# A change to a kernel

A Trainium2 kernel in raw Bass. Each change is traced through the code before it is run; then its result is given, and at the end why.

## The inputs

From the reference program:

~~~python
kernel_name = 'mk_seq_postln_d2_jaxref_r8_0f54eb'
~~~

The reference program's inputs, by name, type and shape:

~~~text
L0_attn_x: float32 [1, 2048, 128]
L0_attn_W_dkv: float32 [128, 32]
L0_attn_W_uk: float32 [32, 512]
L0_attn_W_uv: float32 [32, 512]
L0_attn_W_dq: float32 [128, 64]
L0_attn_W_uq: float32 [64, 512]
L0_attn_W_qr: float32 [64, 256]
L0_attn_W_kr: float32 [128, 32]
L0_attn_W_out: float32 [512, 128]
L0_attn_idx_wq: float32 [128, 256]
L0_attn_idx_wk: float32 [128, 64]
L0_attn_idx_w: float32 [4]
L0_attn_raw_delta: float32 [16]
L0_ffn_w_router: float32 [128, 32]
L0_ffn_w_gate: float32 [32, 128, 128]
L0_ffn_w_up: float32 [32, 128, 128]
L0_ffn_w_down: float32 [32, 128, 128]
L1_attn_gate_W: float32 [1152, 128]
L1_attn_value_W: float32 [128, 128]
L1_attn_gamma: float32 [128]
L1_attn_beta: float32 [128]
L1_ffn_Wg: float32 [8, 128]
L1_ffn_W1: float32 [8, 128, 88]
L1_ffn_W3: float32 [8, 128, 88]
L1_ffn_W2: float32 [8, 88, 128]
L1_ffn_Ws1: float32 [128, 176]
L1_ffn_Ws3: float32 [128, 176]
L1_ffn_Ws2: float32 [176, 128]
~~~

## The kernel

This version passes the check below. Parts that the changes do not touch are left out, as marked.

~~~python
from contextlib import ExitStack
import numpy as np
import concourse.bass as bass
from concourse import mybir
F32 = mybir.dt.float32
U32 = mybir.dt.uint32
ALU = mybir.AluOpType
ACT = mybir.ActivationFunctionType
P = 128
L = 2048
D = 128
NT = L // P
CKV, CQ = 32, 64
NH, DH, DR = 8, 64, 32
HALF = DR // 2
NIH = 4
KTS, LW = 96, 64
# ... lines 18 to 20 left out
QB = 16
NB = P // QB
GPB = 4
NG = NB * GPB
WIN = QB + LW
NS = P + WIN
# ... lines 27 to 38 left out
CH = 512
NCH = L // CH
TPC = CH // P
LN_EPS = 1e-5
SUM_EPS = 1e-20
def keys_of(t):
    return P if t == 0 else P * t + LW
def chunks_of(t):
    return -(-keys_of(t) // CH)
def chunk_base(t):
# ... lines 49 to 54 stand in the diff
    for t in range(NT):
        nxt = chunks_of(t + 1) if t + 1 < NT else 0
        at = [TOP_STEPS if t == 0 else (c + 1) * TOP_STEPS // (nxt + 1) for c in range(nxt)]
        for k in range(TOP_STEPS):
            items.append(("top", t, k))
            items += [("sum", t + 1, c) for c in range(nxt) if at[c] == k + 1]
# ... lines 61 to 67 stand in the diff
        plan, done_at, n, left = {}, {}, N0 + 2, 0.0
        for item in items:
            m = chunk_base(item[1]) + item[2]
            first = N0
            if item[0] == "sum" and m >= 1:
# ... lines 73 to 79 stand in the diff
            left -= cost(item)
        return plan, done_at, n
    level = 2.0
    while lay(level)[2] > INDEX_END:
        level += 0.02
    plan, done_at, _ = lay(level)
    pairs = {}
    for t in range(NT):
        for c in range(chunks_of(t)):
            m = chunk_base(t) + c
            last = done_at[m] - 2
            first = max(last - 1, done_at[m - 2] if m >= 2 else N0, done_at[m - 1] - 2 if m >= 1 else N0)
            for u, n in ((0, first), (1, last)):
                pairs.setdefault(n, []).append((t, 2 * c + u))
    for t in range(1, NT):
        ready = max(n for n, its in plan.items() if ("top", t, TOP_STEPS - 1) in its)
        assert ready < NB * (t - 1) or t <= 2, (t, ready)
    return pairs, plan
C_ID = 0
C_MASK = C_ID + P
C_MASK0 = C_MASK + NS
C_IM = C_MASK0 + NS
C_IM0 = C_IM + P
C_TRI = C_IM0 + P
C_IOTA = C_TRI + P
# ... lines 105 to 107 left out
C_EPS = C_ONES + P
C_PI = C_EPS + 1
C_N = C_PI + 1
def shape_constants():
# ... lines 112 to 119 left out
    first = np.broadcast_to(w[None, :] < LW, (P, WIN))
    for base, loc in ((C_MASK, local), (C_MASK0, first)):
        c[:, base:base + P] = np.where(sel, 0, BIG)
        c[:, base + P:base + NS] = np.where(loc, 0, BIG)
# ... lines 124 to 144 left out
def program(nc, dram, out):
    with ExitStack() as ctx:
        def sb(name, shape, dt=F32):
            return ctx.enter_context(nc.sbuf_tensor(name, shape, dt))
        def sem(name):
            return ctx.enter_context(nc.semaphore(name))
# ... lines 151 to 156 left out
        ident = cst[:, C_ID:C_ID + P]
# ... lines 158 to 176 left out
        w_i = sb("w_i", [P, NIH])
# ... lines 178 to 184 left out
        G = sb("G", [P, 2, NG, P])
# ... lines 186 to 189 left out
        R = sb("R", [P, 2, NIH, CH])
        SC = sb("SC", [P, 2, L])
        top = sb("top", [P, 4, 8])
        QF = sb("QF", [P, NH, P])
        qe = sb("qe", [P, NH, 2, HALF])
        qmu = sb("qmu", [P, NH, 2, HALF])
        qt = sb("qt", [P, 4, NH * 2, HALF])
        Q = sb("Q", [P, 2, P, NH])
        KT = sb("KT", [P, 2, GPB, P])
        S = sb("S", [P, 2, NS])
        PR = sb("PR", [P, 3, 2 * P])
        PT = sb("PT", [P, 2, 2 * P])
        V = sb("V", [WIN, 2, NB, CKV])
        ot_region = sb("ot_region", [P, 2 * NB * QB * NH])
        OT = ot_region[0:CKV, :].rearrange("p (a b q h) -> p a b q h", a=2, b=NB, q=QB)
        nmin = sb("nmin", [P, 2])
        psumr = sb("psumr", [P, 4])
        rinv = sb("rinv", [P, 2])
        xa = sb("xa", [P, D])
# ... lines 209 to 234 left out
        psK = ctx.enter_context(nc.psum_tensor("psK", [P, CH], F32))
        psX = ctx.enter_context(nc.psum_tensor("psX", [P, CH], F32))
        psS = [ctx.enter_context(nc.psum_tensor(f"psS{i}", [P, CH], F32)) for i in range(2)]
        psP = ctx.enter_context(nc.psum_tensor("psP", [P, CH], F32))
        psI = [ctx.enter_context(nc.psum_tensor(f"psI{i}", [P, CH], F32)) for i in range(2)]
        psM = ctx.enter_context(nc.psum_tensor("psM", [P, CH], F32))
# ... lines 241 to 247 stand in the diff
        s_we = [sem(f"s_we{i}") for i in range(2)]
        s_sct = [sem(f"s_sct{i}") for i in range(4)]
        s_g = [[sem(f"s_g{i}_{b}") for b in range(NB)] for i in range(2)]
        CHUNKS = L // CH
        index_pairs, index_steps = index_plan()
# ... lines 253 to 261 left out
        with nc.Block() as block:
            @block.sync
            def _(sp):
# ... lines 265 to 273 left out
                sp.dma_start(w_i[:, :], dram["idx_w"]).then_inc(s["ld_w"], 16)
# ... lines 275 to 295 left out
                for t in range(NT):
                    if t >= 2:
                        sp.wait_ge(s["pv"], NB * (t - 1))
# ... lines 299 to 307 left out
                sp.wait_ge(s["i_relu"], 4 * chunk_base(NT))
# ... lines 309 to 316 left out
                sp.wait_ge(s["q_mm"], NT)
# ... lines 318 to 326 left out
            def _(pool):
# ... lines 328 to 330 left out
                pool.memset(PR[:, :, NS:], 0.0).then_inc(s["zeroed"], 1)
# ... lines 332 to 334 left out
                for t in range(NT):
                    pool.wait_ge(s["idx_ready"], t + 1)
# ... lines 337 to 339 left out
                    for g in range(NG):
                        b = g // GPB
                        if t >= 2 and g % GPB == 0:
                            pool.wait_ge(s["pv"], NB * (t - 2) + b + 1)
# ... lines 344 to 356 left out
            def _(pe):
# ... lines 358 to 369 left out
                for h in range(2):
                    for i in range(8):
                        t = 8 * h + i
                        mm = pe.matmul([psS[0], psM][h][:, 64 * i:64 * i + 64], xT[:, P * t:P * (t + 1)], w_kv[:, :],
                                       start=True, stop=True, skip_group_check=True)
                    mm.then_inc(s["kv_mm"], 1)
                pe.wait_ge(s["ld_late"], 16 * 8)
                for h in range(NH):
                    mm = pe.matmul(psP[0:CQ, CKV * h:CKV * (h + 1)], w_uqT[:, h, :], w_ukT[:, h, :],
                                   start=True, stop=True, skip_group_check=True)
                mm.then_inc(s["w_mm"], 1)
                for j in range(2):
                    pe.wait_ge(s["w_cp"], 1 + j)
                    for h in range(4):
                        mm = pe.matmul(psP[0:CKV, D * h:D * (h + 1)], w_uvT[:, 4 * j + h, :], w_out[:, 4 * j + h, :],
                                       start=True, stop=True, skip_group_check=True)
                    mm.then_inc(s["w_mm"], 1)
                def index_pair(t, u):
                    c, pair = u // 2, u % 2
# ... lines 389 to 392 left out
                    else:
                        pe.wait_ge(s["i_relu"], 2 * m)
                    for i in range(2):
                        lhs = qiT[64 * i:64 * i + 64, pair, P * t:P * (t + 1)]
                        pe.matmul(psI[i][:, 0:w], lhs, kiT[64 * i:64 * i + 64, CH * c:CH * c + w],
                                  start=True, stop=True).then_inc(s["i_mm"], 1)
                def q_project(t):
                    if t == 0:
                        pe.wait_ge(s["w_cp"], 3)
                        pe.wait_ge(s["kproj_cp"], 4 * CHUNKS)
                        pe.wait_ge(s["lat_row"], 4)
                        pe.wait_ge(s["mu"], 4)
                    if t >= 1:
                        pe.wait_ge(s["q_cp"], 2 * t)
                    pe.matmul(psM[:, :], cqT[:, P * t:P * (t + 1)], w_q[:, :], start=True,
                              stop=True).then_inc(s["q_mm"], 1)
                def q_transpose(t, j):
                    if j == 0:
                        pe.wait_ge(s["q_chain"], 10 * (t + 1))
                        pe.wait_ge(s["qf_a"], 3 * (t + 1))
                    else:
                        pe.wait_ge(s["q_cp"], 2 * t + 1)
                    for h in range(4):
                        mm = pe.transpose(psM[:, P * h:P * (h + 1)], QF[:, 4 * j + h, :], ident)
                    mm.then_inc(s["q_t"], 1)
                def front(n):
# ... lines 419 to 424 left out
                    for j in range(GPB):
                        mm = pe.transpose(psK[:, P * j:P * (j + 1)], G[:, t % 2, GPB * b + j, :], ident)
                    mm.then_inc(s["k_t"], 1)
                def scores(n):
                    t, b = divmod(n, NB)
                    pe.wait_ge(s["k_ev"], n + 1)
                    pe.wait_ge(s["q_cp"], 2 * t + 2)
# ... lines 432 to 439 left out
                    pe.matmul(ps[:, P:NS], qb, klocT[:, w0:w0 + WIN],
                              start=True, stop=True, skip_group_check=True).then_inc(s["s_mm"], 1)
                def p_transpose(n):
                    pe.wait_ge(s["p_nrm"], n + 1)
                    if n >= 1:
                        pe.wait_ge(s["p_cp"], n)
                    if n >= 2:
                        pe.wait_ge(s["o_cp"], n - 1)
                    for i in range(2):
                        mm = pe.transpose(psP[:, P * i:P * (i + 1)], PR[:, n % 3, P * i:P * (i + 1)], ident)
                    mm.then_inc(s["p_t"], 1)
                def weighted(n):
                    t, b = divmod(n, NB)
                    pe.wait_ge(s["p_cp"], n + 1)
                    pe.wait_ge(s["v_ld"], 16 * (5 + t))
                    if n >= 1:
                        pe.wait_ge(s["o_cp"], n)
                    o = psP[0:CKV, 2 * P:3 * P]
                    pe.matmul(o, V[:, t % 2, b, :], PT[0:WIN, n % 2, P:2 * P], start=True, stop=False,
                              skip_group_check=True)
                    for j in range(GPB):
                        mm = pe.matmul(o[:, 32 * j:32 * j + 32], G[:, t % 2, GPB * b + j, 3 * DR:],
                                       PT[:, n % 2, 32 * j:32 * j + 32], start=False, stop=(j == GPB - 1),
                                       skip_group_check=True)
                    mm.then_inc(s["pv"], 1)
                def out_project(t):
                    pe.wait_ge(s["o_cp"], NB * (t + 1))
                    if t >= 1:
                        pe.wait_ge(s["rte"], t)
                    for h in range(NH):
                        mm = pe.matmul(PX, OT[:, t % 2, :, :, h].rearrange("p b q -> p (b q)"), w_vo[:, h, :],
                                       start=(h == 0), stop=(h == NH - 1), skip_group_check=True)
                    mm.then_inc(s["y_mm"], 1)
                def x1_transpose(t):
                    pe.wait_ge(s["x1_n"], t + 1)
                    pe.transpose(PX, x1[:, t % 4, :], ident).then_inc(s["x1_t"], 1)
# ... lines 476 to 479 left out
                def cumulate(t):
                    pe.wait_ge(s["rt"], 5 * t + 4)
                    pe.matmul(PX[:, E0:2 * E0], cst[:, C_TRI:C_TRI + P], onehot[:, :], start=True, stop=False,
                              skip_group_check=True)
                    pe.matmul(PX[:, E0:2 * E0], ones, ohsum[:, :], start=False, stop=True,
                              skip_group_check=True).then_inc(s["cum_mm"], 1)
                for n in range(N0, N1):
                    st, b = divmod(n, NB)
                    if 0 <= n - 6 < NT * NB:
                        p_transpose(n - 6)
                    if 0 <= n - 7 < NT * NB:
                        weighted(n - 7)
                    if 0 <= n < NT * NB:
                        front(n)
                    if 0 <= n - 2 < NT * NB:
                        scores(n - 2)
                    if n == -NB:
                        for i in range(NT // 4):
                            if i == 0:
# ... lines 499 to 502 left out
                                pe.wait_ge(s["lT_cp"], i - 1)
                            for j in range(4):
                                pe.transpose([psK, psP][i % 2][:, P * j:P * (j + 1)], lrow[:, 4 * i + j, :],
                                             ident).then_inc(s["lT"], 1)
                    for t, u in index_pairs.get(n, ()):
                        index_pair(t, u)
                    if 0 <= st + 1 < NT:
                        if b == 0:
                            q_project(st + 1)
                        if b == 4:
                            q_transpose(st + 1, 0)
                        if b == 5:
                            q_transpose(st + 1, 1)
                    if 0 <= st - 1 < NT and b == 7:
                        out_project(st - 1)
                    if 0 <= st - 2 < NT:
                        if b == 2:
                            x1_transpose(st - 2)
                        if b == 3:
                            router(st - 2)
                        if b == 5:
                            cumulate(st - 2)
            @block.scalar
            def _(act):
                act.wait_ge(s["ld_raw"], 16)
                act.activation(dlt[:, 0, :], raw[:, :], ACT.Exp, scale=-1.0).then_inc(s["rope_a"], 1)
                act.wait_ge(s["rope"], 3)
                act.activation(dlt[:, 3, :], dlt[:, 2, :], ACT.Sin).then_inc(s["rope_a"], 1)
                act.activation(dlt[:, 4, :], dlt[:, 2, :], ACT.Sin, scale=0.5).then_inc(s["rope_a"], 1)
# ... lines 532 to 534 left out
                for c in range(CHUNKS):
                    for dst, rows in ((kiT[:, :], P), (qiT[:, 0, :], P), (qiT[:, 1, :], P), (cqT[:, :], CQ)):
                        act.wait_ge(s["kproj"], n + 1)
                        to, src = dst[:, CH * c:CH * (c + 1)], banks[n % 4][0:rows, :]
# ... lines 539 to 541 left out
                        act.activation(to, src, ACT.Copy).then_inc(s["kproj_cp"], 1)
                        n += 1
                act.wait_ge(s["mu"], 2)
                for h in range(2):
                    src = [psS[0], psM][h][:, :].rearrange("p (t d) -> p t d", d=64)[:, :, DR:]
                    for dst in (grow, lrow):
                        act.activation(dst[:, 8 * h:8 * h + 8, 3 * DR:], src, ACT.Copy).then_inc(s["lat_row"], 1)
                for h in range(2):
                    act.wait_ge(s["mu"], h + 1)
                    m = kmu[:, 8 * h:8 * h + 8, :]
                    act.activation(m, m, ACT.Exp).then_inc(s["key_l"], 1)
                    act.wait_ge(s["key_l"], 2 * h + 1)
                    act.activation(m, m, ACT.Ln, bias=1.0).then_inc(s["key_l"], 1)
                act.wait_ge(s["w_mm"], 1)
                act.activation(w_q[:, 0:NH * CKV], psP[0:CQ, 0:NH * CKV], ACT.Copy).then_inc(s["w_cp"], 1)
                for j in range(2):
                    act.wait_ge(s["w_mm"], 2 + j)
                    act.activation(w_vo[:, 4 * j:4 * j + 4, :].rearrange("p h d -> p (h d)"), psP[0:CKV, :],
                                   ACT.Copy).then_inc(s["w_cp"], 1)
                def relu_pair(t, u):
                    c, pair = u // 2, u % 2
# ... lines 563 to 573 stand in the diff
                        act.wait_ge(s["q_t"], 2 * t)
                    act.activation(QF[:, :, 3 * DR:], psM[:, 0:NH * CKV].rearrange("p (h d) -> p h d", h=NH),
                                   ACT.Copy, scale=-SCALE).then_inc(s["qf_a"], 1)
                    act.activation(qe[:, :, :, :], qe[:, :, :, :], ACT.Exp).then_inc(s["q_e"], 1)
                    act.wait_ge(s["q_e"], 2 * t + 1)
                    act.activation(qe[:, :, :, :], qe[:, :, :, :], ACT.Ln, bias=1.0).then_inc(s["q_e"], 1)
                def q_copies(t):
                    act.wait_ge(s["q_chain"], 10 * t + 6)
                    act.activation(QF[:, :, DR:DR + HALF], QF[:, :, HALF:DR], ACT.Copy).then_inc(s["qf_a"], 1)
                    act.activation(QF[:, :, DR + HALF:2 * DR], QF[:, :, 0:HALF], ACT.Copy,
                                   scale=-1.0).then_inc(s["qf_a"], 1)
                def q_evac(t, j):
                    act.wait_ge(s["q_t"], 2 * t + j + 1)
                    if t >= 2 and j == 0:
                        act.wait_ge(s["s_mm"], NB * (t - 1))
                    act.activation(Q[:, t % 2, :, 4 * j:4 * j + 4].rearrange("p q h -> p h q"),
                                   psM[:, :].rearrange("p (h q) -> p h q", h=4), ACT.Copy).then_inc(s["q_cp"], 1)
                def exps(n):
                    act.wait_ge(s["s_min"], n + 1)
                    if n == 0:
                        act.wait_ge(s["zeroed"], 5)
                    if n >= 3:
# ... lines 596 to 601 stand in the diff
                        act.wait_ge(s["s_mm"], n - 1)
                    act.activation(KT[:, n % 2, :, :].rearrange("p g i -> p (g i)"), psK[:, :],
                                   ACT.Copy).then_inc(s["k_ev"], 1)
                def p_copy(n):
                    act.wait_ge(s["p_t"], n + 1)
                    if n >= 1:
                        act.wait_ge(s["pv"], n)
                    act.activation(PT[:, n % 2, :], psP[:, 0:2 * P], ACT.Copy).then_inc(s["p_cp"], 1)
                def o_copy(n):
                    t, b = divmod(n, NB)
                    act.wait_ge(s["pv"], n + 1)
                    if b == 0 and t >= 2:
                        act.wait_ge(s["y_mm"], t - 1)
                    act.activation(OT[:, t % 2, b, :, :].rearrange("p q h -> p (q h)"), psP[0:CKV, 2 * P:3 * P],
                                   ACT.Copy).then_inc(s["o_cp"], 1)
                def norm_scale(t):
                    act.wait_ge(s["bn"], 2 * t + 2)
                    act.activation(lnv[:, 0, 0:1], mv[:, 0, 1:2], ACT.Ln,
                                   bias=cst[:, C_EPS:C_EPS + 1]).then_inc(s["ln_a"], 1)
                    act.wait_ge(s["ln_a"], 2 * t + 1)
                    act.activation(lnv[:, 1, 0:1], lnv[:, 0, 0:1], ACT.Exp, scale=-0.5).then_inc(s["ln_a"], 1)
                def x1_copy(t):
                    act.wait_ge(s["x1_n"], t + 1)
                    act.activation(xr[:, t, :], x1[:, t % 4, :], ACT.Copy, scale=2.0).then_inc(s["x1d"], 1)
                    act.wait_ge(s["x1_t"], t + 1)
                    act.activation(x1T[:, :], PX, ACT.Copy).then_inc(s["x1_cp"], 1)
                def gate_exp(t):
                    act.wait_ge(s["rt"], 5 * t + 1)
                    act.activation(rex[:, :], rlog[:, :], ACT.Exp, bias=rsm[:, 0:1],
                                   accum_out=rsm[:, 1:2]).then_inc(s["lg_e"], 1)
                for n in range(N0, N1):
                    st, b = divmod(n, NB)
                    if 0 <= n - 1 < NT * NB:
                        k_copy(n - 1)
                    if 0 <= n - 6 < NT * NB:
                        p_copy(n - 6)
                    if 0 <= n - 7 < NT * NB:
                        o_copy(n - 7)
                    for t, u in index_pairs.get(n - 1, ()):
# ... lines 641 to 646 stand in the diff
                            act.activation(klocT[:, PAD + CH * i:PAD + CH * (i + 1)], [psK, psP][i % 2][:, :],
                                           ACT.Copy).then_inc(s["lT_cp"], 1)
                    if 0 <= st + 1 < NT:
                        if b == 1:
                            q_softplus(st + 1)
                        if b == 3:
                            q_copies(st + 1)
                        if b == 5:
                            q_evac(st + 1, 0)
                        if b == 6:
                            q_evac(st + 1, 1)
                    if 0 <= st - 2 < NT:
                        if b == 0:
                            norm_scale(st - 2)
                        if b == 3:
                            x1_copy(st - 2)
                        if b == 5:
                            gate_exp(st - 2)
            @block.vector
            def _(dve):
                rope = [0]
                def link(ins):
                    rope[0] += 1
                    ins.then_inc(s["rope"], 1)
                    dve.wait_ge(s["rope"], rope[0])
# ... lines 672 to 674 left out
                link(dve.tensor_scalar(dlt[:, 2, :], dlt[:, 1, :], float(-2 * np.pi), float(np.pi),
                                       ALU.mult, ALU.add))
                dve.wait_ge(s["rope_a"], 3)
                link(dve.tensor_tensor(dlt[:, 5, :], dlt[:, 4, :], dlt[:, 4, :], ALU.mult))
                link(dve.tensor_scalar(dlt[:, 6, :], dlt[:, 5, :], 2.0, -1.0, ALU.mult, ALU.add))
                link(dve.tensor_scalar(dlt[:, 7, :], dlt[:, 3, :], -1.0, None, ALU.mult))
# ... lines 681 to 684 left out
                for k, (a, b, op) in enumerate(((cr, sr, ALU.subtract), (sr, cr, ALU.add))):
                    link(dve.tensor_tensor(rtmp[:, 0, 0:2, :], a, cd, ALU.mult))
                    link(dve.tensor_tensor(rtmp[:, 1, 0:2, :], b, sd, ALU.mult))
# ... lines 688 to 690 left out
                for k in range(3):
                    c, sn = tab[:, 2 * k, :, :], tab[:, 2 * k + 1, :, :]
                    for dst, a, b, op in ((2 * k, c, sn, ALU.subtract), (2 * k + 1, sn, c, ALU.add)):
                        link(dve.tensor_tensor(rtmp[:, 0, :, :], a, cdr, ALU.mult))
                        link(dve.tensor_tensor(rtmp[:, 1, :, :], b, sdr, ALU.mult))
                        link(dve.tensor_tensor(rot[:, dst, :, :], rtmp[:, 0, :, :], rtmp[:, 1, :, :], op))
                link(dve.tensor_scalar(rot[:, 0:4, :, :].rearrange("p a t f -> p (a t f)"),
                                       rot[:, 0:4, :, :].rearrange("p a t f -> p (a t f)"), -SCALE, None, ALU.mult))
# ... lines 699 to 713 left out
                for i, (a, b, op) in enumerate(((m1, m2, ALU.subtract), (m2, m1, ALU.add))):
                    link(dve.tensor_tensor(rtmp[:, 0, :, :], a, ck, ALU.mult))
                    link(dve.tensor_tensor(rtmp[:, 1, :, :], b, sk, ALU.mult))
                    dve.tensor_tensor(lrow[:, :, 2 * DR + HALF * i:2 * DR + HALF * (i + 1)], rtmp[:, 0, :, :],
                                      rtmp[:, 1, :, :], op).then_inc(s["lrot"], 1)
                    dve.wait_ge(s["lrot"], i + 1)
                def combine(t, c):
# ... lines 721 to 736 stand in the diff
                    dve.tensor_tensor(dst, dst, cst[:, m:m + P], ALU.add).then_inc(s["im"], 1)
                def topk_step(t, k):
                    r, what = divmod(k, 3)
                    a = SC[:, t % 2, 0:keys_of(t)]
                    if k == 0:
                        dve.wait_ge(s["im"], t + 1)
                    if k > 0:
                        dve.wait_ge(s["topk"], 12 * t + k)
                    if k == 11:
                        dve.transpose(idx[:, t, :], idxf[:, :]).then_inc(s["topk"], 1)
                        dve.wait_ge(s["topk"], 12 * t + 12)
                        dve.sem_inc(s["idx_ready"], 1)
# ... lines 749 to 755 left out
                    ins.then_inc(s["topk"], 1)
                def q_min(t):
                    dve.wait_ge(s["q_mm"], t + 1)
                    if t >= 1:
                        dve.wait_ge(s["q_chain"], 10 * t)
                    dve.tensor_scalar(qe[:, :, :, :], psM[:, NH * CKV:].rearrange("p (h k f) -> p h k f", h=NH, k=2),
                                      30.0, None, ALU.min).then_inc(s["q_chain"], 1)
                def q_rotate(t, part):
                    base = 10 * t
                    if part == 0:
                        dve.wait_ge(s["q_e"], 2 * t + 2)
                        dve.wait_ge(s["qf_a"], 3 * t + 1)
                        dve.tensor_tensor(qmu[:, :, :, :], qe[:, :, :, :],
                                          psM[:, NH * CKV:].rearrange("p (h k f) -> p h k f", h=NH, k=2),
                                          ALU.max).then_inc(s["q_chain"], 1)
                        dve.wait_ge(s["q_chain"], base + 2)
                    mu2d = qmu[:, :, :, :].rearrange("p h k f -> p (h k) f")
                    for k in (2 * part, 2 * part + 1):
                        dve.tensor_tensor(qt[:, k, :, :], mu2d,
                                          rot[:, k:k + 1, t, :].to_broadcast([P, NH * 2, HALF]),
                                          ALU.mult).then_inc(s["q_chain"], 1)
                    dve.wait_ge(s["q_chain"], base + (4 if part == 0 else 8))
# ... lines 778 to 780 left out
                    if t >= 1:
                        dve.wait_ge(s["q_t"], 2 * t)
                    dve.tensor_tensor(QF[:, :, o:o + HALF], tc[:, :, 0, :], ts[:, :, 1, :],
                                      ALU.subtract).then_inc(s["q_chain"], 1)
                    dve.tensor_tensor(QF[:, :, o + HALF:o + DR], ts[:, :, 0, :], tc[:, :, 1, :],
                                      ALU.add).then_inc(s["q_chain"], 1)
                def g_rotate(n):
                    t, b = divmod(n, NB)
                    dve.wait_ge(s_g[t % 2][b], 64 * (t // 2 + 1))
                    g = G[:, t % 2, GPB * b:GPB * (b + 1), 0:2 * DR]
                    dve.tensor_tensor(g, g, rank_tab[:, :, :, :].rearrange("p a k f -> p (a k f)")[:, None, :]
                                      .to_broadcast([P, GPB, 2 * DR]), ALU.mult).then_inc(s["g_rot"], 1)
                def s_minimum(n):
                    t, b = divmod(n, NB)
                    dve.wait_ge(s["s_mm"], n + 1)
                    if n >= 2:
                        dve.wait_ge(s["p_exp"], n - 1)
                    m = C_MASK0 if t == 0 and b < 4 else C_MASK
# ... lines 799 to 810 stand in the diff
                    dve.wait_ge(s["y_add"], t + 1)
                    dve.bn_stats(out=stats[:, 0, :], in_=xa[:, :]).then_inc(s["bn"], 1)
                    dve.wait_ge(s["bn"], 2 * t + 1)
                    dve.bn_aggr(out=mv[:, 0, :], in_=stats[:, 0, :]).then_inc(s["bn"], 1)
                def normalize(t):
# ... lines 816 to 820 left out
                    dve.tensor_scalar(x1[:, t % 4, :], xa[:, :], mv[:, 0, 0:1], lnv[:, 1, 0:1], ALU.subtract,
                                      ALU.mult).then_inc(s["x1_n"], 1)
                def route(t):
# ... lines 824 to 830 left out
                    dve.tensor_scalar(rsm[:, 0:1], r8[:, 0:1], -1.0, None, ALU.mult).then_inc(s["rt"], 1)
# ... lines 832 to 837 left out
                def place(t):
                    dve.wait_ge(s["cum_mm"], t + 1)
                    dve.tensor_tensor(ohsum[:, :], ohsum[:, :], onehot[:, :], ALU.add).then_inc(s["rt"], 1)
                    dve.tensor_tensor_reduce(out=rjunk[:, :], in0=PX[:, E0:2 * E0], in1=onehot[:, :], scale=1.0,
                                             scalar=0.0, op0=ALU.mult, op1=ALU.add,
# ... lines 843 to 847 left out
                    dve.scalar_tensor_tensor(out=rsm[:, 6:7], in0=rsm[:, 2:3], scalar=float(C0), in1=rsm[:, 3:4],
                                             op0=ALU.mult, op1=ALU.add).then_inc(s["rt_a"], 1)
                    dve.wait_ge(s["rt_a"], 4 * t + 4)
                    dve.tensor_tensor(gm[:, t:t + 1], rsm[:, 5:6], rsm[:, 4:5], ALU.mult).then_inc(s["plc"], 1)
                    dve.tensor_scalar(rsm[:, 7:8], rsm[:, 4:5], -2.0 * NSLOT, 2.0 * NSLOT - 1.0, ALU.mult,
# ... lines 853 to 857 left out
                                      ALU.add).then_inc(s["slots_ready"], 1)
                for n in range(N0, N1):
                    st, b = divmod(n, NB)
                    if 0 <= n + 1 < NT * NB:
                        g_rotate(n + 1)
# ... lines 863 to 869 stand in the diff
                        if b == 2:
                            q_rotate(st + 1, 0)
                        if b == 3:
                            q_rotate(st + 1, 1)
                    if 0 <= st - 2 < NT:
                        if b == 0:
                            add_and_stats(st - 2)
                        if b == 1:
                            normalize(st - 2)
                        if b == 4:
                            route(st - 2)
                        if b == 6:
                            place(st - 2)
                    for kind, t, i in index_steps.get(n, ()):
                        if kind == "sum":
                            combine(t, i)
                            if i == chunks_of(t) - 1:
                                index_mask(t)
                        else:
# ... lines 889 to 891 left out
        for region, view, parts in (
                ("G", flat, (("x2", NT * D), ("x2T", L), ("vT", L + 2 * ROLL), ("acc", CH), ("tmp", CH), ("mvs", 64))),
                ("R", R[:, :, :, :].rearrange("p a h n -> p (a h n)"), (("yg", NT * D), ("sig", 4 * CH))),
                ("SC", SC[:, :, :].rearrange("p a n -> p (a n)"),
                 (("xb", 2 * EG * D), ("xbT", 2 * EG * C0), ("hid", EG * C0), ("sil", EG * C0), ("yb", 2 * EG * D))),
                ("Q", Q[:, :, :, :].rearrange("p a q h -> p (a q h)"), (("x3", 2 * CH), ("x3T", 2 * CH))),
                ("OT", ot_region[:, :], (("sl", 2 * CH), ("hd", 2 * CH))),
                ("KT", KT[:, :, :, :].rearrange("p a g n -> p (a g n)"), (("n1", CH), ("s2", CH))),
                ("QF", QF[:, :, :].rearrange("p h n -> p (h n)"), (("accf", CH), ("res", CH))),
                ("PT", PT[:, :, :].rearrange("p a n -> p (a n)"), (("tmpP", CH),)),
                ("PR", PR[:, :, :].rearrange("p a n -> p (a n)"), (("accP", CH),))):
# ... lines 903 to 906 left out
            assert at <= view.shape[1], (region, at)
# ... lines 908 to 911 left out
def second_part(nc, dram, out, ctx, sem, m, k):
    cst, ident, xr, gm, w_ex, s_we = k["cst"], k["ident"], k["xr"], k["gm"], k["w_ex"], k["s_we"]
# ... lines 914 to 934 left out
    def sb(name, shape, dt=F32):
        return ctx.enter_context(nc.sbuf_tensor(name, shape, dt))
# ... lines 937 to 963 left out
    with nc.Block() as block:
# ... lines 965 to 981 left out
        def _(pool):
# ... lines 983 to 1006 left out
            for j in range(-1, NCH):
                if j + 1 < NCH:
                    c = j + 1
                    for i, g in enumerate(POOL_GATES):
# ... lines 1011 to 1014 left out
                        if i == 0:
                            if c >= 1:
                                pool.wait_ge(s["acc_done"], c)
                            pool.tensor_tensor(accP, v, sig[:, n % 4, :], ALU.mult).then_inc(s["prodP"], 1)
                        else:
                            pool.wait_ge(s["prodP"], base + 2 * i - 1)
                            pool.tensor_tensor(tmpP, v, sig[:, n % 4, :], ALU.mult).then_inc(s["prodP"], 1)
# ... lines 1022 to 1030 left out
        def _(pe):
            def expert_front(g):
# ... lines 1033 to 1035 left out
                for e in range(EG):
                    mm = pe.transpose(bank[g % 2][:, C0 * e:C0 * (e + 1)], xb[0:C0, g % 2, e, :], ident[0:C0, 0:C0])
                mm.then_inc(s["xbt"], 1)
# ... lines 1039 to 1042 left out
                for e in range(EG):
                    mm = pe.matmul(bank[2][:, C0 * e:C0 * (e + 1)], w_ex[:, g % 2, 0, e, :],
                                   xbT[:, g % 2, C0 * e:C0 * (e + 1)], start=True, stop=True, skip_group_check=True)
                mm.then_inc(s["gate"], 1)
                if g >= 1:
                    pe.wait_ge(s["hid"], g)
                for e in range(EG):
                    mm = pe.matmul(bank[3][:, C0 * e:C0 * (e + 1)], w_ex[:, g % 2, 1, e, :],
                                   xbT[:, g % 2, C0 * e:C0 * (e + 1)], start=True, stop=True, skip_group_check=True)
                mm.then_inc(s["up"], 1)
            def expert_down(g):
# ... lines 1054 to 1056 left out
                for e in range(EG):
                    mm = pe.matmul(bank[4 + g % 2][0:C0, D * e:D * (e + 1)], hid[:, C0 * e:C0 * (e + 1)],
                                   w_ex[:, g % 2, 2, e, :], start=True, stop=True, skip_group_check=True)
                mm.then_inc(s["y_mm"], 1)
# ... lines 1061 to 1063 left out
            for c in range(NCH):
# ... lines 1065 to 1067 left out
                for t in range(TPC):
                    mm = pe.transpose(bank[c % 2][:, P * t:P * (t + 1)], x2[:, TPC * c + t, :], ident)
                mm.then_inc(s["x2_t"], 1)
# ... lines 1071 to 1086 left out
            def mixed_transpose(c):
                pe.wait_ge(s["acc_done"], c + 1)
                pe.wait_ge(s["sig"], NGATE * (c + 1))
                for t in range(TPC):
                    mm = pe.transpose(bank[0][:, P * t:P * (t + 1)], acc[:, P * t:P * (t + 1)], ident)
                mm.then_inc(s["o_t"], 1)
            def x3_transpose(c):
                pe.wait_ge(s["lnc"], 10 * (c + 1))
                for t in range(TPC):
                    mm = pe.transpose(bank[0][:, P * t:P * (t + 1)], x3[:, c % 2, t, :], ident)
                mm.then_inc(s["x3_t"], 1)
            def route_logits(c):
                pe.wait_ge(s["x3_cp"], c + 1)
                for t in range(TPC):
                    mm = pe.matmul(bank[1][:, E1 * t:E1 * (t + 1)], x3T[:, c % 2, P * t:P * (t + 1)], w_g8,
                                   start=True, stop=True, skip_group_check=True)
                mm.then_inc(s["lg_mm"], 1)
# ... lines 1104 to 1115 left out
            def ffn_down(c, i):
# ... lines 1117 to 1122 left out
                for t in range(TPC):
                    for p in parts:
                        mm = pe.matmul(bank[6 + m_ % 2][:, D * t:D * (t + 1)],
                                       hd[0:H1, (NHC * c + p) % 2, P * t:P * (t + 1)], w_down[:, ORDER[p], :],
                                       start=(p == parts[0]), stop=(p == parts[-1]), skip_group_check=True)
                mm.then_inc(s["d_mm"], 1)
# ... lines 1129 to 1144 left out
        def _(act):
            for g in range(NEG):
# ... lines 1147 to 1153 left out
                act.activation(yb[0:C0, g % 2, :, :].rearrange("p e n -> p (e n)"), bank[4 + g % 2][0:C0, :],
                               ACT.Copy).then_inc(s["y_cp"], 1)
# ... lines 1156 to 1158 left out
            for c in range(NCH):
                act.wait_ge(s["x2_t"], c + 1)
                act.activation(x2T[:, CH * c:CH * (c + 1)], bank[c % 2][:, :], ACT.Copy).then_inc(s["x2_cp"], 1)
            for c in range(NCH):
                act.wait_ge(s["v_mm"], c + 1)
                act.activation(vT[:, ROLL + CH * c:ROLL + CH * (c + 1)], bank[2 + c][:, :],
                               ACT.Copy).then_inc(s["v_cp"], 1)
            act.wait_ge(s["v_cp"], NCH)
            act.activation(vT[:, 0:ROLL], vT[:, L:L + ROLL], ACT.Copy).then_inc(s["wrap"], 1)
            act.activation(vT[:, ROLL + L:], vT[:, ROLL:2 * ROLL], ACT.Copy).then_inc(s["wrap"], 1)
            for j in range(-1, NCH):
# ... lines 1170 to 1185 left out
                if j + 1 < NCH:
                    c = j + 1
                    act.wait_ge(s["rt"], 14 * c + 2)
                    act.activation(lg[:, :, :], lg[:, :, :], ACT.Exp).then_inc(s["lexp"], 1)
        @block.vector
        def _(dve):
            for g in range(NEG):
# ... lines 1193 to 1200 left out
                dve.tensor_tensor(hid, sil, bank[3][:, 0:GC], ALU.mult).then_inc(s["hid"], 1)
            for c in range(NCH):
                dve.wait_ge(s_yg[c], 16 * TPC)
                for i in range(TPC):
                    t = TPC * c + i
                    dve.scalar_tensor_tensor(out=yg[:, t, :], in0=yg[:, t, :], scalar=gm[:, t:t + 1],
                                             in1=xr[:, t, :], op0=ALU.mult, op1=ALU.add).then_inc(s["z"], 1)
# ... lines 1208 to 1217 left out
                for i in range(TPC):
                    t = TPC * c + i
                    dve.tensor_scalar(x2[:, t, :], yg[:, t, :], mv[:, i, 0:1], rstd[:, i:i + 1], ALU.subtract,
                                      ALU.mult).then_inc(s["x2_n"], 1)
# ... lines 1222 to 1447 left out
~~~

## The check

Each version is built for the chip and then run in the instruction-level simulator with its race detector on. The run must end, and the outputs must be finite and agree with the reference within bounds. A version can fail by a data race, a semaphore race, a deadlock, NaN or inf, wrong values, a read of memory that it has not written, or a refusal by the build. The simulator fills memory that was never written with NaN and refuses most reads of bytes that still belong to an earlier tile.

## Change 1, to the kernel above

~~~diff
--- before.py
+++ after.py
@@ -49,6 +49,7 @@
     return sum(chunks_of(u) for u in range(t))
 N0, N1 = -2 * NB, NT * NB + 2 * NB
 INDEX_END = NB * (NT - 2) - 6
+START_ROOM = 0.6
 TOP_STEPS = 12
 def index_plan():
     items = [("sum", 0, c) for c in range(chunks_of(0))]
@@ -61,7 +62,7 @@
     def cost(item):
         kind, t, i = item
         if kind == "sum":
-            return (3 * 1.16 + 0.7) * min(CH, keys_of(t) - CH * i) / 1000 + 0.2
+            return 3 * 1.16 * min(CH, keys_of(t) - CH * i) / 1000 + 0.2
         return (1.04 * keys_of(t) / 1000 + 0.07) if i < TOP_STEPS - 1 else 0.1
     other = (0.7, 0.6, 1.6, 1.3, 0.5, 0.0, 0.7, 0.0)
     def lay(level):
@@ -73,7 +74,10 @@
                 first = done_at[m - 1] + 2 if n >= -6 else done_at[m - 2] + 2 if m >= 2 else N0
             while left <= 0 or n < first:
                 n += 1
-                left = min(left, 0.0) + max(0.0, level - (1.0 if n >= 3 else 0.0) - (other[n % NB] if n >= -NB else 0.0))
+                if n < 0:
+                    left = min(left, 0.0) + START_ROOM
+                else:
+                    left = min(left, 0.0) + max(0.0, level - (1.0 if n >= 3 else 0.0) - other[n % NB])
             plan.setdefault(n, []).append(item)
             if item[0] == "sum":
                 done_at[m] = n
@@ -241,7 +245,7 @@
         PX = psX[:, 0:P]
         names = """ld_cst ld_x ld_w ld_raw ld_late zeroed z_ready zslots kv_mm
             w_mm w_cp kproj kproj_cp lat_row mu_row key_l mu lrot kr_out val_out g_rot lT lT_cp rope rope_a
-            i_mm i_relu comb im topk idx_ready q_mm q_a q_e q_chain qf_a q_t q_cp
+            i_mm i_relu i_first comb im topk idx_ready q_mm q_a q_e q_chain qf_a q_t q_cp
             k_t k_ev s_mm s_min p_exp p_t p_cp pv orec p_nrm o_cp v_ld
             y_mm y_add bn ln_a x1_n x1d x1_t x1_cp lg_mm lg_e rt_a rt cum_mm lg_cp rte plc slots_ready ld_l1""".split()
         s = {n: sem("s_" + n) for n in names}
@@ -563,11 +567,17 @@
                     w = min(CH, keys_of(t) - CH * c)
                     m = 2 * chunk_base(t) + u
                     if m // 2 >= 2:
-                        act.wait_ge(s["comb"], 4 * (m // 2 - 1))
+                        act.wait_ge(s["comb"], 3 * (m // 2 - 1))
                     for i in range(2):
                         act.wait_ge(s["i_mm"], 2 * m + i + 1)
                         act.activation(R[:, (m // 2) % 2, 2 * pair + i, 0:w], psI[i][:, 0:w],
                                        ACT.Relu).then_inc(s["i_relu"], 1)
+                    if pair == 0:
+                        if c == 0 and t >= 2:
+                            act.wait_ge(s["topk"], TOP_STEPS * (t - 1))
+                        act.wait_ge(s["i_relu"], 2 * m + 1)
+                        act.activation(SC[:, t % 2, CH * c:CH * c + w], R[:, (m // 2) % 2, 0, 0:w], ACT.Copy,
+                                       scale=w_i[:, 0:1]).then_inc(s["i_first"], 1)
                 def q_softplus(t):
                     act.wait_ge(s["q_chain"], 10 * t + 1)
                     if t >= 1:
@@ -596,6 +606,10 @@
                         act.wait_ge(s["p_t"], n - 2)
                     act.activation(PR[:, n % 3, 0:NS], S[:, n % 2, :], ACT.Exp, bias=nmin[:, n % 2:n % 2 + 1],
                                    scale=-1.0, accum_out=psumr[:, n % 4:n % 4 + 1]).then_inc(s["p_exp"], 1)
+                def p_norm(n):
+                    act.wait_ge(s["orec"], n + 1)
+                    pr = PR[:, n % 3, 0:NS]
+                    act.activation(pr, pr, ACT.Copy, scale=rinv[:, n % 2:n % 2 + 1]).then_inc(s["p_nrm"], 1)
                 def k_copy(n):
                     act.wait_ge(s["k_t"], n + 1)
                     if n >= 2:
@@ -641,6 +655,8 @@
                         relu_pair(t, u)
                     if 0 <= n - 4 < NT * NB:
                         exps(n - 4)
+                    if 0 <= n - 5 < NT * NB:
+                        p_norm(n - 5)
                     if n == -NB:
                         for i in range(NT // 4):
                             act.wait_ge(s["lT"], 4 * i + 4)
@@ -721,16 +737,15 @@
                     w = min(CH, keys_of(t) - CH * c)
                     m = chunk_base(t) + c
                     dst = SC[:, t % 2, CH * c:CH * c + w]
-                    if c == 0 and t >= 2:
-                        dve.wait_ge(s["topk"], 12 * (t - 1))
+                    dve.wait_ge(s["i_first"], m + 1)
                     dve.wait_ge(s["i_relu"], 4 * (m + 1))
-                    dve.tensor_scalar(dst, R[:, m % 2, 0, 0:w], w_i[:, 0:1], None, ALU.mult).then_inc(s["comb"], 1)
                     for h in range(1, NIH):
-                        dve.wait_ge(s["comb"], 4 * m + h)
+                        if h > 1:
+                            dve.wait_ge(s["comb"], 3 * m + h - 1)
                         dve.scalar_tensor_tensor(out=dst, in0=R[:, m % 2, h, 0:w], scalar=w_i[:, h:h + 1], in1=dst,
                                                  op0=ALU.mult, op1=ALU.add).then_inc(s["comb"], 1)
                 def index_mask(t):
-                    dve.wait_ge(s["comb"], 4 * chunk_base(t + 1))
+                    dve.wait_ge(s["comb"], 3 * chunk_base(t + 1))
                     lo = keys_of(t) - P
                     m = C_IM0 if t == 0 else C_IM
                     dst = SC[:, t % 2, lo:lo + P]
@@ -799,12 +814,11 @@
                     dve.tensor_tensor_reduce(out=S[:, n % 2, :], in0=psS[n % 2][:, 0:NS], in1=cst[:, m:m + NS],
                                              scale=1.0, scalar=3.0e38, op0=ALU.add, op1=ALU.min,
                                              accum_out=nmin[:, n % 2:n % 2 + 1]).then_inc(s["s_min"], 1)
-                def p_norm(n):
+                def row_inverse(n):
                     dve.wait_ge(s["p_exp"], n + 1)
+                    if n >= 2:
+                        dve.wait_ge(s["p_nrm"], n - 1)
                     dve.reciprocal(rinv[:, n % 2:n % 2 + 1], psumr[:, n % 4:n % 4 + 1]).then_inc(s["orec"], 1)
-                    dve.wait_ge(s["orec"], n + 1)
-                    pr = PR[:, n % 3, 0:NS]
-                    dve.tensor_scalar(pr, pr, rinv[:, n % 2:n % 2 + 1], None, ALU.mult).then_inc(s["p_nrm"], 1)
                 def add_and_stats(t):
                     dve.wait_ge(s["y_mm"], t + 1)
                     dve.tensor_tensor(xa[:, :], PX, xr[:, t, :], ALU.add).then_inc(s["y_add"], 1)
@@ -863,7 +877,7 @@
                     if 0 <= n - 3 < NT * NB:
                         s_minimum(n - 3)
                     if 0 <= n - 5 < NT * NB:
-                        p_norm(n - 5)
+                        row_inverse(n - 5)
                     if 0 <= st + 1 < NT:
                         if b == 1:
                             q_min(st + 1)
~~~

### Trace

1. Hunks, in order.
   - `START_ROOM = 0.6`: a new constant for the planner.
   - `cost`: a sum loses 0.7 per 1000 keys.
   - `lay`: iterations with n < 0 now give room 0.6.
   - `i_first`: one new semaphore.
   - `relu_pair`: the `comb` factor goes from 4 to 3. ACT writes the first head into SC[:, t % 2], after a wait on `topk` when c == 0 and t >= 2, reading R and w_i.
   - `p_norm`: moved to ACT, on PR and rinv.
   - ACT loop: `p_norm(n - 5)` after `exps(n - 4)`.
   - `combine`: the first multiply is gone, and it waits on `i_first`.
   - `index_mask`: factor 3.
   - `row_inverse`: DVE reciprocal with a wait on `p_nrm`.
   - DVE loop: calls `row_inverse`.

2. Counts of `comb`. Chunk m gives three increments (h = 1, 2, 3). h = 2 waits for 3m+1 and h = 3 for 3m+2. `index_mask` waits for 3*chunk_base(t+1), the total. For ACT, chunk M waits for 3*(M-1), which means chunks 0..M-2 are combined, so R slot M % 2 is free. ACT's own read of R head 0 of chunk M-2 is covered too, since DVE's h = 1 waited for `i_first`. The counts agree.

3. Counts of `i_first` and `i_relu` on ACT. For pair 0, m is even and the first Relu brings `i_relu` to 2m+1, the value awaited before the copy reads R. ScalarE's same-engine read after write is therefore covered by a semaphore. `i_first` gets one increment per chunk, and DVE waits for m+1. Closed.

4. Operands. An ACTIVATE with Copy and a [P,1] pointer scale is a form the Trainium skill's page "ScalarE: Activation LUTs" allows (scale as a `[128,1]` operand). w_i arrives on `ld_w`. ACT's own or inherited wait for it lies in left-out lines, so nothing is decided there.

5. PR and rinv. DVE writes rinv[n % 2] after `p_nrm` >= n-1, so the reader of n-2 is done. ACT `p_norm(n)` waits for `orec` n+1, which followed `p_exp` n+1, so PR is written. PE waits for `p_nrm` n+1. As for order, `p_norm(n-5)` in ACT iteration n needs DVE iteration n, which needs `p_exp` from ACT iteration n-1. That alone has no cycle.

6. The new cross-engine wait: `act.wait_ge(s["topk"], TOP_STEPS * (t - 1))`. It is met when top(t-2, 11) has run. Before, DVE waited for its own earlier step, but now ACT stands still. Question: can ACT reach this wait in an iteration that DVE needs in order to get to top(t-2, 11)?
   - ACT runs pair n in iteration n+1, before `exps`.
   - DVE iteration d runs `row_inverse(d-5)` before its index steps, and that needs `exps(d-5)` from ACT iteration d-1.
   - So there is a cycle when top(t-2,11) sits in DVE iteration d and ACT waits in an iteration <= d-1, with d >= 5.
   - Pair 0 normally runs at done-3, ACT iteration done-2. The cycle closes if d >= done-1.

7. The level. The sum of keys is 128 + 16320 = 16448. Tops: 11*(1.04*16.448 + 0.07*16) + 1.6 = about 202.1. Sums: 3.48*16.448 + 0.2*40 = about 65.2. Total 267.3. Start room is 13*0.6 = 7.8. For n = 0..106 the room is 107L - 73.1 (other) - 104. So L is about 4.1. Rooms: n=0: 3.4, n=1: 3.5, n=2: 2.5, n=3: 1.8, n=4: 2.6, n=5: 3.1, n=6: 2.4. Cumulative: 7.8 before n=0, then 11.2, 14.7, 17.2, 19.0, 21.6, 24.7, 27.1.

8. The early plan by hand, with cumulative cost before each item:
   - sum(0,0) at n=-13, sum(1,0) at -9, sum(2,0) at 5.47, n=-4.
   - top(1,11) at 8.13, n=0; sum(3,0) at 10.64, n=0.
   - top(2,11) at 14.42, n=1; sum(4,0) at 16.66, n=2.
   - sum(4,1) at 20.79, n=4 (its first is 2+2).
   - top(3,11) at 22.82, n=5.
   - four steps of top(4), 0.669 each; sum(5,0) at 25.59, n=6 (its first is 4+2).

9. Tiles 3 and 4 against the wait.
   - Tile 3: done is 0, pair 0 at -3, ACT iteration -2 waits for DVE iteration 0. There DVE has no `row_inverse`, and its earlier sums had their relus. It passes.
   - Tile 4: done is 2, pair 0 at -1, ACT iteration 0 waits for DVE iteration 1. DVE needs only `q_min(1)`, from PE `q_project(1)` at n=0. PE's second pair needs `i_relu`, whose increments come before ACT's new wait. It passes.

10. Tile 5. m = chunk_base(5) = 6, done_at[6] = 6, last = 4, first = max(3, done_at[4] = 2, done_at[5]-2 = 2) = 3. `relu_pair(5, 0)` runs in ACT iteration 4 and waits for `topk` >= 48. The 48th increment is the transpose of top(3,11), in DVE iteration 5. Before its index steps DVE iteration 5 runs `row_inverse(0)`, which waits for `p_exp` >= 1. That is `exps(0)`, called as `exps(n - 4)` in ACT iteration 4, after the loop `relu_pair(t, u)`. ACT waits for DVE and DVE for ACT.

11. Does the rounding of L matter? top(3,11) at 22.82 lies between 21.6 and 24.7, a margin of over 1. sum(5,0) is held at 6 by its first even if the room grows, and stays below 27.1. An L off by 0.1 changes nothing. Later tiles have the same tight shape: for t=8, three steps of about 1.07 stand between top(6,11) and sum(8,0), often less than two iterations.

12. The assertion on `ready`. For t = 3 it is 5 < 16, and the growth afterwards is bounded by 106, below 112 for t = 15. No refusal is seen here.

13. Weighing. Steps 2, 3 and 5 close. The wait for the w_i load stays unseen. The cycle at tile 5 is fixed by queue order and stands on every schedule: ACT iteration 4 at `topk` >= 48, DVE iteration 5 at `p_exp` >= 1. The forecast is a deadlock, with the only doubt being the hand-made plan.

Verdict before the run: it deadlocks (chance of passing: 6 in 100).

### Result

The version deadlocked.

~~~text
DeadlockException: Deadlock detected!
simulate(): machine quiescent with 19 timeline(s) still parked — deadlock:
  Core 0: ACT waits for DVE, DVE waits for ACT.
  Core 0: ACT is stuck at I-6332 (EventSemaphore, just before kernel.py:579): s_topk (Sem130) is 45 and must be >= 48. DVE I-9068 
~~~

## Trying a fix

Step 10 found this cycle: ACT stands before line 579 with `s_topk` at 45 of 48, the three missing steps belonging to tile 3. The DVE part is cut. The write must follow everything DVE needs before that iteration's index steps, so the end of ACT iteration `done_at[m] - 1` fits.

~~~diff
--- before.py
+++ after.py
@@ -573,10 +573,12 @@
                         act.activation(R[:, (m // 2) % 2, 2 * pair + i, 0:w], psI[i][:, 0:w],
                                        ACT.Relu).then_inc(s["i_relu"], 1)
-                    if pair == 0:
-                        if c == 0 and t >= 2:
-                            act.wait_ge(s["topk"], TOP_STEPS * (t - 1))
-                        act.wait_ge(s["i_relu"], 2 * m + 1)
-                        act.activation(SC[:, t % 2, CH * c:CH * c + w], R[:, (m // 2) % 2, 0, 0:w], ACT.Copy,
-                                       scale=w_i[:, 0:1]).then_inc(s["i_first"], 1)
+                def first_head(t, c):
+                    w = min(CH, keys_of(t) - CH * c)
+                    m = chunk_base(t) + c
+                    if c == 0 and t >= 2:
+                        act.wait_ge(s["topk"], TOP_STEPS * (t - 1))
+                    act.wait_ge(s["i_relu"], 4 * (m + 1))
+                    act.activation(SC[:, t % 2, CH * c:CH * c + w], R[:, m % 2, 0, 0:w], ACT.Copy,
+                                   scale=w_i[:, 0:1]).then_inc(s["i_first"], 1)
                 def q_softplus(t):
                     act.wait_ge(s["q_chain"], 10 * t + 1)
@@ -679,4 +681,7 @@
                         if b == 5:
                             gate_exp(st - 2)
+                    for kind, t, c in index_steps.get(n + 1, ()):
+                        if kind == "sum":
+                            first_head(t, c)
             @block.vector
             def _(dve):
~~~

A sum in DVE iteration D gets its first head at the end of ACT iteration D-1, after `exps`, `p_norm` and `q_evac`. DVE can then reach the awaited top step, which precedes the sum in its queue. Both relu pairs are issued by D-1, so `i_relu` 4(m+1) is reachable, and `i_first` still rises once per chunk. The unseen `ld_w` wait and left-out waits in `route` remain risks, but small ones. Chance of passing: 86 in 100.

The patched version passed the check.

The run confirms that `first_head` at the end of ACT iteration D-1 cures the deadlock and that no other fault shows in the simulator; the patched version was not run on a chip. The first head is now written later in ACT's queue, at the end of iteration D-1 and behind both relu pairs, but the work stays on ACT. "The write must follow" is too strong: `lay` could instead space the sum from the awaited top step. The forecast's word on `ld_w` and `route` rests on left-out lines.

## Why change 1 failed

Each engine runs its waits in queue order, so the order of the printed calls decides the case: a wait on another engine may not stand before something that engine needs first. Before the change DVE waited on its own earlier step, which its own queue had already issued. A chip would hang too (not run); the Trainium skill's page "Debugging Trainium Hangs" lists unsatisfiable semaphore waits as a cause.

The trace in hindsight. The forecast was right, and by the right cause. Step 10 decided it, with the plan of step 8.

Steps 6 and 10 name `row_inverse` as what holds DVE. They miss that `s_minimum(n - 3)` stands before it in the DVE loop and, for n = 5, already waits for `p_exp` >= 1, so the cycle would close even without `row_inverse(0)`. Step 9's "DVE needs only `q_min(1)`" is also too narrow: DVE iteration 1 starts with `g_rotate(2)`, which waits for the gathers on `s_g`; the failing run got past it. The recount gives L about 4.08, with cumulative cost 21.21 before top(3,8), in iteration 4, and 21.75 before top(3,9), in iteration 5. That leaves 45 increments, as observed.

The failing run settles the doubt about the hand-made plan, and that tiles 3 and 4 get through. It also shows that the `ready` assertion of step 12 did not fire; that step recounted only t = 3 and t = 15. Step 4 left the wait for the w_i load to left-out lines; the patched version's pass shows no fault there in the simulator. Step 11's remark on tile 8 is an estimate, never reached in the failing run.

To carry over. When a wait moves from the engine that makes the increment to another in-order engine, find the iteration in which each side reaches its line, and check that the producer, up to that increment, needs nothing the waiting engine issues after the wait. The place of the wait in its queue or a distance held by the planner can guarantee this.
